# A change to a kernel

A Trainium2 kernel in raw Bass. Each change is traced through the code before it is run; then its result is given, and at the end why.

## The inputs

From the reference program:

~~~python
kernel_name = 'mk_conv_preact_d4_conv_nchw32_r2_b2d618'
~~~

The reference program's inputs, by name, type and shape:

~~~text
x: float32 [4, 32, 256, 256]
L0_conv_weight: float32 [32, 32, 3, 3]
L0_conv_bias: float32 [32]
L1_conv_weights1: float32 [32, 32, 32, 32]
L1_conv_weights2: float32 [32, 32, 32, 32]
L2_conv_conv_w: float32 [32, 32]
L2_conv_conv_b: float32 [32]
L3_conv_conv_w: float32 [1152, 201]
L3_conv_bn_gamma: float32 [1152]
L3_conv_bn_beta: float32 [1152]
L3_conv_bn_mean: float32 [1152]
L3_conv_bn_var: float32 [1152]
~~~

## The kernel

This version passes the check below. Parts that the changes do not touch are left out, as marked.

~~~python
import itertools
from contextlib import ExitStack
import concourse.bass as bass
from concourse import mybir
ALU = mybir.AluOpType
ACT = mybir.ActivationFunctionType
AX = mybir.AxisListType
F32 = mybir.dt.float32
BF16 = mybir.dt.bfloat16
F32R = mybir.dt.float32r
ds = bass.ds
B, C, H, W = 4, 32, 256, 256
P = 128
HO, WO = H // 2, W // 2
PW = WO + 2
IMG_N = (HO + 2) * PW
MODES = 32
RT = 4
NT = HO // RT
TILE = RT * WO
NPOOL = 5
KW = 52
TAPS3 = 9
FEAT = C * 3
EPS = 1e-5
NCH, CR = 8, 16
CN = CR * WO
L1PE = NT + 8 + 2
NPAIR = NT // 2
RP = 2 * RT
NBLK = HO // RP
UN = RT * PW
OUTS = [16 * (NT // 4 - (k > 1)) for k in range(4)]
ARENA = 27968
LINKS = 78
ADDS = 8 + 7
NADDS = ADDS * NPAIR
NTWO = 3 * NPAIR
MIX_AT = (0, 1, 2, 3, 8, 1, 0, 8, 2, 3, 8, 1, 4, 5, 6, 7)
MIX_DONE = (1, 0, 4, 2, 3, 7, 5, 6, 9, 8, 11, 10, 12, 14, 13, 15)
MIX_DVE = (1, 4, 7, 9, 11, 14)
MIX_POOL = (0, 2, 3, 5, 6, 8, 10, 12, 13, 15)
FR = RT + 1
FN = FR * PW
NSH = 6
MXR = 3 * 3 * 3 * WO
MXI = MXR // 3
NW5 = 15
FIRST = (20, 21, 24)
EARLY = 32
AHEAD = 2
MAXV = 127.0
MAGIC = 12582912.0
MAX_ROWS = [(i, jj) for i in range(3) for jj in range(3)]
CST = {}
# ... lines 56 to 60 left out
CST_N = _n
def shifts(radius, m, n):
    found = [(d, 2 * d + m - n + radius) for d in (-1, 0, 1)]
    found = [(d, k) for d, k in found if 0 <= k <= 2 * radius]
    return found[0][0], found[0][1], len(found)
def pool_adds(k, n):
    return n if k == 0 else 8 + n - (n >= 3)
def pool_windows(parity):
    return [(i * H // NPOOL - parity + 1) // 2 for i in range(NPOOL)]
def build(nc, x, w0, b0, w2, w2t, b2, mixw, w3a, w3b, bn, cst, out):
    with ExitStack() as ctx:
        def sb(name, n, dt=F32):
            return ctx.enter_context(nc.sbuf_tensor(name, [P, n], dt))
        def sem(name):
            return ctx.enter_context(nc.semaphore(name))
        work_at = -(-nc.sbuf_base // 32) * 32
        work = sb("work", ARENA)
        workr = nc.alloc_sbuf_tensor_at("workr", [P, ARENA], F32R, offset=work_at)
        img = sb("img", IMG_N)
        consts = sb("consts", CST_N)
        w0q = sb("w0q", 288, BF16)
        taps0 = sb("taps0", 9 * P, BF16)
        w2r = sb("w2r", P)
        w2c = sb("w2c", P)
        w5 = [sb(f"w5_{n}", 9 * P, F32R) for n in range(4)]
        bnst = sb("bnst", NT * 6)
        small = sb("small", 288)
        psum = ctx.enter_context(nc.psum_tensor("psum", [P, 8, 512], F32))
        SMALL_BANK = 6
        bn_dram = nc.dram_tensor("bn_dram", (2, 9 * P), F32, kind="Internal").ap()
        mx_dram = nc.dram_tensor("mx_dram", (HO + 1, MXR), F32, kind="Internal").ap()
        grid = img[:, :].rearrange("p (r w) -> p r w", w=PW)
        def rows(r, n, c=1, w=WO):
            return grid[:, ds(r, n), c:c + w]
        def tile4(ap):
            return ap.rearrange("p (r w) -> p r w", w=WO)
        def cs(name, p0=0, p1=P):
            return consts[p0:p1, CST[name][0]:CST[name][1]]
        def wk(off, n, p0=0, p1=P):
            return work[p0:p1, off:off + n]
        used = [0]
        def col(n=1):
            used[0] += n
            assert used[0] <= 288
            return small[:, used[0] - n:used[0]]
        mx, mn, sm, sq = col(16), col(16), col(16), col(16)
        st8, mu0, rs0, ve0, sd0, tmp4, tmp5 = col(8), col(4), col(4), col(4), col(4), col(4), col(4)
        amax2, adiag, invs, cscale = col(2), col(2), col(2), col(1)
        a0, o0 = col(4), col(4)
        mv, mom, ve, sd, rstd, tmp1, nmr, std = col(2), col(2), col(1), col(1), col(1), col(1), col(1), col(1)
        pb, bp, b0c, b2c = col(1), col(1), col(1), col(1)
        be = col(9)
        sums2 = col(34)
        sm2, sq2 = sums2[:, 0:17], sums2[:, 17:34]
# ... lines 115 to 120 left out
        def wkr(off, n):
            return workr[:, off:off + n]
        xa = [wk(4096 * k, 4096) for k in range(2)]
        junk = [wk(8192 + 2048 * k, 2048).bitcast(BF16) for k in range(2)]
        scale_row = wk(12288, 1152)
        w3_raw = [wk(16384 + 1152 * k, 1152) for k in range(2)]
        w0f = wk(18688, 288)
        w3_hi = [wkr(18976 + 1152 * k, 1152) for k in range(2)]
        w3_lo = [wkr(21280 + 1152 * k, 1152) for k in range(2)]
        q16 = work[:, 0:IMG_N // 2].bitcast(BF16)
        qgrid = q16.rearrange("p (r w) -> p r w", w=PW)
        ybuf = [wk(9360 + 2048 * k, 2048) for k in range(2)]
        tb = [wk(14300 + 512 * k, 512) for k in range(2)]
        CONV_BANKS = (6, 7, 0, 1)
        xt = wk(0, 16384)
        dft_a = wk(16384, 4096)
        ostack = wk(16384, 4096)
        rrow = wk(20480, 64)
        lrow = wk(20544, 256)
        spec = wk(20800, C * MODES)
        wr = [wk(at, 1024) for at in (21824, 22848, 23872, 24896, 16384, 17408, 18432, 19456, 26944)]
        mixed = [wk(25920 + 512 * h, 512) for h in range(2)]
# ... lines 143 to 158 left out
        TERMS = ((3, (4, 5)), (1, (6, 7)), (0, (0, 2)), (2, (1, 3)))
        pairs = img[:, :].rearrange("p (t two w) -> p t two w", two=2, w=PW)
        def tap_parts(taps, radius, quads):
            ts = taps.rearrange("p (dy dx n o) -> p dy dx n o", dy=3, dx=3, n=4)
            for m2, m1, n2, n1 in itertools.product(range(2), repeat=4):
                if 2 * m2 + m1 in quads:
                    dy, ky, ny = shifts(radius, m1, n1)
                    dx, kx, nx = shifts(radius, m2, n2)
                    yield (ts[:, dy + 1:dy + 1 + ny, dx + 1:dx + 1 + nx, 2 * n2 + n1, :], slice(64 * m2 + 32 * m1, 64 * m2 + 32 * m1 + 32),
                           slice(ky, ky + 2 * ny - 1, 2), slice(kx, kx + 2 * nx - 1, 2))
        fsp = psum[:, 4:6, :].rearrange("p a n -> p (a n)")[:, 0:25 * C].rearrange("p (ky kx o) -> p ky kx o", ky=5, kx=5)
        def urow(t, i):
            return t[:, UN * i:UN * i + UN].rearrange("p (r w) -> p r w", w=PW)
# ... lines 172 to 188 left out
        s_minmax, s_sums = sem("s_minmax"), sem("s_sums")
        s_mom0, s_mom0ps, s_var0, s_root0 = sem("s_mom0"), sem("s_mom0ps"), sem("s_var0"), sem("s_root0")
        s_amax, s_amaxps, s_adiag, s_adps = sem("s_amax"), sem("s_amaxps"), sem("s_adiag"), sem("s_adps")
        s_bnc, s_bnvar, s_bnroot, s_bnsc, s_bnd, s_bnrow, s_w3 = (
            sem("s_bnc"), sem("s_bnvar"), sem("s_bnroot"), sem("s_bnsc"), sem("s_bnd"), sem("s_bnrow"), sem("s_w3"))
        s_mx0, s_tail, s_guard = sem("s_mx0"), sem("s_tail"), sem("s_guard")
        s_pre, s_link = sem("s_pre"), sem("s_link")
        s_x = [sem(f"s_chunk{e}") for e in range(NCH)]
        s_ab, s_y, s_clip, s_q = sem("s_ab"), sem("s_y"), sem("s_clip"), sem("s_q")
        s_conv0, s_t0, s_x1 = sem("s_conv0"), sem("s_t0"), sem("s_x1")
        s_gnin, s_gnps, s_ve, s_sd, s_rstd = sem("s_gnin"), sem("s_gnps"), sem("s_ve"), sem("s_sd"), sem("s_rstd")
        s_l1pe, s_l1act, s_l1dve = sem("s_l1pe"), sem("s_l1act"), sem("s_l1dve")
        s_row, s_rowps, s_spec = sem("s_row"), sem("s_rowps"), sem("s_spec")
        s_w = [sem(f"s_mixw{k}") for k in range(9)]
        s_prodv, s_prod, s_mix, s_dup, s_ost, s_gz = sem("s_prodv"), sem("s_prod"), sem("s_mix"), sem("s_dup"), sem("s_ost"), sem("s_gz")
        s_inv, s_inva, s_invd, s_y1, s_x2 = sem("s_inv"), sem("s_inva"), sem("s_invd"), sem("s_y1"), sem("s_x2")
        s_pg, s_filt, s_fdiag, s_fsp, s_fbc, s_taps = (sem("s_pg"), sem("s_filt"), sem("s_fdiag"), sem("s_fsp"),
                                                       sem("s_fbc"), sem("s_taps"))
        s_conv2, s_x3, s_edge = sem("s_conv2"), sem("s_x3"), sem("s_edge")
# ... lines 208 to 217 left out
        s_y3, s_pd, s_acc = sem("s_y3"), sem("s_pd"), sem("s_acc")
        s_out = [sem(f"s_out{k}") for k in range(4)]
        s_held, s_res, s_ident = sem("s_held"), sem("s_res"), sem("s_ident")
        def hold(eng, s, value):
            eng.wait_ge(s, value)
            eng.sem_inc(s_held, 1)
        V, A, G, T = nc.vector, nc.scalar, nc.gpsimd, nc.tensor
        sbk = psum[:, SMALL_BANK, :]
        class Chain:
            def __init__(self, eng, s, base):
                self.eng, self.s, self.base, self.n = eng, s, base, 0
            def __call__(self, ins):
                self.n += 1
                ins.then_inc(self.s, 1)
                self.eng.wait_ge(self.s, self.base + self.n)
        def load_maxima(eng, t8, p):
            eng.dma_start(xp[p][64:91, :].bitcast(F32).rearrange("p (r w) -> p r w", w=WO),
                          mx_dram.rearrange("r (n w) -> n r w", w=WO)[:, ds(t8, RP), :]).then_inc(s_odd[p], 16)
        def swapped(d, h):
            return psum[:, (0, 1, 7, 6)[2 * h + d], 256 * h:256 * h + 256]
        def weights_in(b, c):
            k = MIX_AT[c]
            return s_w[k], 16 * (b * MIX_AT.count(k) + MIX_AT[:c + 1].count(k))
        def product(c):
            w2o = wr[MIX_AT[c]].rearrange("p (o m) -> p o m", o=2)
            return w2o, w2o, spec[:, 512 * (c // 8):512 * (c // 8) + 512].unsqueeze(1).to_broadcast([P, 2, 512])
        block = ctx.enter_context(nc.Block())
        @block.sync
        def _(sp):
# ... lines 247 to 261 left out
            for b in range(B):
                def load_chunk(b, e):
                    sp.wait_ge(s_res, b * NT + (4 * e + 4))
                    sp.dma_start(rows(1 + CR * e, CR),
                                 x[b, :, CN * e:CN * (e + 1)].rearrange("p (r w) -> p r w", w=WO)
                                 ).then_inc(s_x[e], 16)
# ... lines 268 to 273 left out
                def load_weights(c):
                    k = MIX_AT[c]
                    sp.dma_start(wr[k], mixw[:, 1024 * c:1024 * c + 1024]).then_inc(s_w[k], 16)
# ... lines 277 to 285 left out
                def load_planes(u8, k):
                    n9 = ds(u8 * PW, 9 * PW)
                    sp.dma_start(a_t[k][0:32, :], img[0:32, n9]).then_inc(s_ab3[k], 16)
                    sp.dma_start(b_t[k][0:32, PW:10 * PW], img[32:64, n9]).then_inc(s_ab3[k], 16)
                    sp.dma_start(a_t[k][64:128, :], img[0:64, n9]).then_inc(s_ab3[k], 16)
                    sp.dma_start(a_t[k][32:64, :], img[64:96, n9]).then_inc(s_ab3[k], 16)
                    sp.dma_start(b_t[k][32:64, PW:10 * PW], img[96:128, n9]).then_inc(s_ab3[k], 16)
                    sp.dma_start(b_t[k][64:128, PW:10 * PW], img[64:128, n9]).then_inc(s_ab3[k], 16)
                def load_pixels(u8, k):
                    for q in range(4):
                        for n in range(4):
                            sp.dma_start(r_t[k][32 * n:32 * n + 32, 9 * PW * q:9 * PW * (q + 1)],
                                         img[32 * q:32 * q + 32, ds(u8 * PW, 9 * PW)]).then_inc(s_inr[k], 16)
                def store(n):
                    hold(sp, s_acc, b * NADDS + (n // 2 * ADDS + pool_adds(n % 2, 8) + 8))
                    sp.dma_start(out[b, :, TILE * n:TILE * n + TILE], acc_t[n % 4]).then_inc(s_out[n % 4], 16)
# ... lines 302 to 329 left out
                for p in range(2):
                    hold(sp, s_ab3[p], b * (96 * (NPAIR // 2)) + 96 * (NPAIR // 2))
                    hold(sp, s_inr[p], b * (256 * (NPAIR // 2)) + 256 * (NPAIR // 2))
            for k in range(4):
                sp.wait_ge(s_out[k], B * OUTS[k] + 1)
            sp.wait_ge(s_tail, 16 + B * 32)
        @block.tensor
        def _(pe):
            def bank(n):
                return psum[:, n, :]
            def image_row(r):
                return img[:, r * PW + 1:r * PW + 1 + WO]
            pe.sem_inc(s_t0, 4)
            pe.wait_ge(s_const, 16 * 8)
            pe.wait_ge(s_mom0, 1)
            T.matmul(sbk[:, 0:8], cs("group"), st8, start=True, stop=True).then_inc(s_mom0ps, 1)
            pe.wait_ge(s_amax, 1)
            T.transpose(sbk[0:2, 128:256], amax2, cs("ident")).then_inc(s_amaxps, 1)
            pe.wait_ge(s_adiag, 1)
            T.matmul(sbk[:, 256:258], ones_row[0:2, :], adiag[0:2, :], start=True, stop=True).then_inc(s_adps, 1)
            def group_stats(b, g):
                pe.wait_ge(s_gnin, b * 3 + (g + 1))
                T.matmul(sbk[:, 0:2], cs("group"), mv, start=True, stop=True).then_inc(s_gnps, 1)
            for b in range(B):
                with pe.Fori(0, NCH) as e:
                    for v in range(4):
                        if v == 0:
                            pe.wait_ge(s_q, b * (NCH + 1) + e + 1)
                        if v == 3:
                            pe.wait_ge(s_q, b * (NCH + 1) + e + 2)
                        if v == 2 and b:
                            pe.wait_ge(s_pd, b * (9 * NT) + 18)
                        pe.wait_ge(s_t0, b * NT + e * 4 + (v + 1))
                        for s in range(9):
                            mm = T.matmul(bank(CONV_BANKS[v]), taps0[:, P * s:P * s + P],
                                          qgrid[:, ds(e * CR + (v * RT + s // 3), RT), s % 3:s % 3 + WO],
                                          start=(s == 0), stop=(s == 8))
                        mm.then_inc(s_conv0, 1)
                pe.wait_ge(s_x1, b * NT + (NT + 2))
                pe.wait_ge(s_w5, 16 * NW5)
                for g in range(NT):
                    if g >= 4:
                        pe.wait_ge((s_l1act, s_l1dve)[g % 2], b * (22, 18)[g % 2] + (g // 2 - 1))
                    for r in range(RT):
                        mm = T.transpose(bank(2 + g % 4)[:, P * r:P * r + P], image_row(RT * g + r + 1), cs("ident"))
                    mm.then_inc(s_l1pe, 1)
                dw = cs("dftw").rearrange("p (m f) -> p m f", m=2)
                hc = cs("dfth").rearrange("p (m s k) -> p m s k", m=2, s=2)
                av = dft_a.rearrange("p (m c s l) -> p m c s l", m=2, c=C, s=2)
                def across_rows(h):
                    pe.wait_ge(s_l1act, b * 22 + (18 + 4 * h))
                    pe.wait_ge(s_l1dve, b * 18 + 18)
                    for m1 in range(2):
                        for s in range(2):
                            mm = T.matmul(bank(h), hc[:, m1, s, :], av[:, m1, 16 * h:16 * h + 16, s, :],
                                          start=(m1 + s == 0), stop=(m1 + s == 2))
                    mm.then_inc(s_l1pe, 1)
# ... lines 387 to 409 left out
                def across_halves(i, h):
                    for d in range(2):
                        mm = T.matmul(swapped(d, h), cs("twice")[:, P * d:P * d + P],
                                      mixed[i][:, 256 * h:256 * h + 256], start=(i == 0), stop=(i == 1))
                    return mm
# ... lines 415 to 467 left out
                for g in range(NT):
                    if g % 4 == 0:
                        pe.wait_ge(s_gn3, b * NCH + (g // 4 + 1))
                    if g >= 4:
                        pe.wait_ge(s_mxr, b * NT + (g - 3))
# ... lines 473 to 483 left out
                def features(j, v):
                    p, k = divmod(v, 2)
                    hi, lo = (t[k].rearrange("p (r w) -> p r w", w=PW)[:, 1:FR, 1:WO + 1] for t in (gh, gl))
                    pe.wait_ge(s_gl, b * NT + j * 4 + (v + 1))
                    pe.wait_ge(s_shh, b * (4 * NT) + j * 16 + (4 * v + 4))
                    pe.wait_ge(s_shl, b * (2 * NT) + j * 8 + (2 * v + 2))
                    return ((0, hi, P), (0, lo, P), (1, hi, P), (2, ys[k], P), (3, xs[p][k], 93))
                def product(m, n, terms, parts):
                    for i in parts:
                        wt, ft, kr = terms[i]
                        mm = T.matmul(bank(m % 6), w5[wt][0:kr, P * n:P * n + P], ft[0:kr], start=(i == 0), stop=(i == 4))
                    return mm
                def tile(j, v, first=False):
                    terms = features(j, v)
                    if v % 2 == 0:
                        pe.wait_ge(s_odd[v // 2], b * (16 * NT // 4) + j * 16 + 16)
                    for n in range(9):
                        m = 9 * v + n
                        if first and m == 5:
                            pe.wait_ge(s_mxz, b * 8 + 8)
                            pe.wait_ge(s_mxl, b * 4 + 4)
                        pe.wait_ge(s_pd, b * (9 * NT) + j * 36 + (m + 13))
                        product(m, n, terms, range(5)).then_inc(s_y3, 1)
                tile(0, 0, first=True)
# ... lines 508 to 513 left out
        def _(act):
# ... lines 515 to 520 left out
            for b in range(B):
                for i in range(4):
                    act.wait_ge(s_xa[i % 2], b * 32 + (16 * (i // 2) + 16))
                    act.wait_ge(s_ident, b * 4 + (i + 1))
                    A.activation(junk[0], xa[i % 2], ACT.Identity, accum_out=sm[:, ds(b * 4 + i, 1)]).then_inc(s_ident, 1)
                    act.wait_ge(s_sums, b * 4 + (i + 2))
                    A.activation(junk[1], xa[i % 2], ACT.Square, accum_out=sq[:, ds(b * 4 + i, 1)]).then_inc(s_sums, 1)
            act.wait_ge(s_w3, 2)
            act.wait_ge(s_tail, 16)
# ... lines 530 to 533 left out
            def root(b, g):
                act.wait_ge(s_ve, b * 3 + (g + 1))
                A.activation(sd, ve, ACT.Sqrt, scale=-1.0).then_inc(s_sd, 1)
            for b in range(B):
                act.wait_ge(s_ab, 1)
                if b:
                    act.wait_ge(s_fmax, b * NT)
                def to_grid(e):
                    act.wait_ge(s_x[e], b * 16 + 16)
                    if e >= 2:
                        act.wait_ge(s_q, b * (NCH + 1) + (e - 1))
                    A.activation(tile4(ybuf[e % 2]), rows(1 + CR * e, CR), ACT.Identity,
                                 bias=o0[:, b:b + 1], scale=a0[:, b:b + 1]).then_inc(s_y, 1)
                for e in range(3):
                    to_grid(e)
                for e in range(NCH):
                    for v in range(4):
                        act.wait_ge(s_conv0, b * NT + (4 * e + v + 1))
                        act.wait_ge(s_x1, b * NT + (4 * e + v + 1))
                        A.activation(tb[v % 2], psum[:, CONV_BANKS[v], :], ACT.Identity, bias=b0c, scale=cscale).then_inc(s_t0, 1)
                    if e + 3 < NCH:
                        to_grid(e + 3)
                with act.Fori(0, NT // 4) as j:
                    for k in range(2):
                        act.wait_ge(s_l1pe, b * L1PE + j * 4 + (2 * k + 1))
                        A.copy(xt.rearrange("p (m r) -> p m r", r=HO)[:, :, ds(j * (4 * RT) + 2 * RT * k, RT)],
                               psum[:, 2 + 2 * k, :].rearrange("p (r m) -> p m r", r=RT)).then_inc(s_l1act, 1)
                for g, turn in ((0, 1), (2, 3), (4, 5), (5, 7), (6, 8), (7, 9)):
                    act.wait_ge(s_l1pe, b * L1PE + (NT + turn))
                    at = 2048 * (g // 2 % 2) + 1024 * (g // 4) + 512 * (g % 2)
                    A.copy(dft_a[:, at:at + 512], psum[:, 2 + g % 4, :]).then_inc(s_l1act, 1)
                    if g == 0:
                        root(b, 0)
# ... lines 567 to 572 left out
                for g in range(16):
                    act.wait_ge(s_inv, b * 16 + (g + 1))
                    A.copy(gsp[0:64, :, 0:64].rearrange("p r (m o) -> p o m r", m=2)[:, 2 * g:2 * g + 2, :, :],
                           psum[0:64, 2 + g % 4, :].rearrange("p (o m r) -> p o m r", o=2, m=2)).then_inc(s_inva, 1)
                def sums1(n, t0, tiles):
                    act.wait_ge(s_x2, b * NT + (t0 + tiles))
                    src = rows(RT * t0 + 1, RT * tiles)
                    dst = unused[:, 0:TILE * tiles].rearrange("p (r w) -> p r w", w=WO)
                    act.wait_ge(s_sum1, b * 18 + (2 * n + 1))
                    A.activation(dst, src, ACT.Identity, accum_out=sm2[:, n + 7:n + 8]).then_inc(s_sum1, 1)
                    act.wait_ge(s_sum1, b * 18 + (2 * n + 2))
                    A.activation(dst, src, ACT.Square, accum_out=sq2[:, n + 7:n + 8]).then_inc(s_sum1, 1)
                for n in range(7):
                    sums1(n, 4 * n, 4)
# ... lines 587 to 589 left out
                def high2(j, p, free=True):
                    for h in range(2):
                        act.wait_ge(s_u, b * (4 * NBLK) + j * 8 + (4 * p + 2 * h + 2))
                        if free:
                            act.wait_ge(s_conv2, b * (4 * NBLK) + j * 8 + (4 * p + 2 * h - 6))
                        half = slice(2 * UN * h, 2 * UN * h + 2 * UN)
                        A.activation(uh[p][:, half], ut[p][:, half], ACT.Identity, scale=(0.5 if h == 0 else 1.0)
                                     ).then_inc(s_uh, 1)
                def copy_third(j, p):
                    blk = 2 * j + p
                    act.wait_ge(s_conv2, b * (4 * NBLK) + (4 * blk + 2))
                    act.wait_ge(s_mid, b * (2 * NBLK) + (2 * blk + 4))
                    A.copy(third, psum[:, 6 + p, :]).then_inc(s_third, 1)
                def squares(blk):
                    act.wait_ge(s_edge, b * NBLK + (blk + 1))
                    act.wait_ge(s_sum2, b * (2 * NBLK) + 2 * blk + 1)
                    A.activation(unused[:, 0:2 * TILE].rearrange("p (r w) -> p r w", w=WO), rows(8 * blk + 1, RP), ACT.Square,
                                 accum_out=sq2[:, blk:blk + 1]).then_inc(s_sum2, 2)
                def sums(j, p):
                    blk = 2 * j + p
                    act.wait_ge(s_edge, b * NBLK + (blk + 1))
                    r8 = rows(8 * blk + 1, RP)
                    act.wait_ge(s_sum2, b * (2 * NBLK) + 2 * blk + 1)
                    A.activation(unused[:, 0:2 * TILE].rearrange("p (r w) -> p r w", w=WO), r8, ACT.Identity,
                                 accum_out=sm2[:, ds(blk, 1)]).then_inc(s_sum2, 1)
                    act.wait_ge(s_sum2, b * (2 * NBLK) + 2 * blk + 2)
                    A.activation(unused[:, 0:2 * TILE].rearrange("p (r w) -> p r w", w=WO), r8, ACT.Square,
                                 accum_out=sq2[:, ds(blk, 1)]).then_inc(s_sum2, 1)
                act.wait_ge(s_x2, b * NT + NT)
                high2(0, 0, free=False)
                act.wait_ge(s_fsp, b + 1)
                act.wait_ge(s_clear, b + 1)
                for dst, q, ky, kx in tap_parts(taps2[:, 0:9 * P], 2, (2, 3)):
                    A.activation(dst[q], fsp[q, ky, kx, :], ACT.Identity, scale=rstd[q, :]).then_inc(s_fbc, 1)
                high2(0, 1, free=False)
                copy_third(0, 0)
# ... lines 626 to 644 left out
                def record(mq, r0, r1, turn):
                    for v in (0, 2):
                        A.copy(mzq[0:r1, v, :, 1:3, :], mq[0:r1]).then_inc(s_mxz, 1)
                        A.copy(mzq[0:r1, v, :, 0, 1:WO], mq[0:r1, :, 1, 0:WO - 1]).then_inc(s_mxz, 1)
                    act.wait_ge(s_mxz, b * 8 + 4 * turn)
                    act.wait_ge(s_mxl, b * 4 + 2 * turn)
                    act.wait_ge(s_guard, b * 3 + 3)
                    act.dma_start(mx_dram[r0:r1, MXI:MXR], mz[r0:r1, :].bitcast(F32)).then_inc(s_mxd, 16)
                    act.dma_start(mx_dram[r0 + 1:r1 + 1, 0:MXI], mz[r0:r1, MXI:2 * MXI].bitcast(F32)).then_inc(s_mxd, 16)
# ... lines 654 to 659 left out
                def shifted(j, p, k):
                    act.wait_ge(s_ab3[p], b * (96 * (NPAIR // 2)) + j * 96 + 96)
                    act.wait_ge(s_gl, b * NT + j * 4 + (2 * p + k))
                    at = RT * k * PW
                    A.copy(fps[0:64, :], b_t[p][0:64, at:at + FN]).then_inc(s_b0, 1)
                    A.copy(fps[64:128, :], b_t[p][64:128, PW + at - 1:PW + at - 1 + FN]).then_inc(s_b0, 1)
                def high(j, p, k, free=True):
                    act.wait_ge(s_fmax, b * NT + j * 4 + (2 * p + k + 1))
                    if free:
                        act.wait_ge(s_y3, b * (9 * NT) + j * 36 + (18 * p + 9 * k - 9))
                    A.copy(gh[k], fps).then_inc(s_gh, 1)
                def sides(t):
                    g = t.bitcast(F32).rearrange("p (r w) -> p r w", w=PW)
                    return g[32:64, 1:FR, 0:WO], g[96:128, 0:RT, 1:WO + 1]
                def side_high(j, p, k):
                    act.wait_ge(s_gh, b * NT + j * 4 + (2 * p + k + 1))
                    left, up = sides(gh[k])
                    for dst in (xs[p][k], ys[k]):
                        A.copy(tile4(dst[0:32, :]), left).then_inc(s_shh, 1)
                        A.copy(tile4(dst[32:64, :]), up).then_inc(s_shh, 1)
                def side_low(j, p, k):
                    act.wait_ge(s_gl, b * NT + j * 4 + (2 * p + k + 1))
                    left, up = sides(gl[k])
                    A.copy(tile4(ys[k][64:96, :]), left).then_inc(s_shl, 1)
                    A.copy(tile4(ys[k][96:128, :]), up).then_inc(s_shl, 1)
                def restore(j, v):
                    act.wait_ge(s_out[v % 4], b * OUTS[v % 4] + j * 16 + (16 * (v // 4) + 1))
                    A.activation(tile4(acc_t[v % 4]), rows(j * (4 * RT) + (v * RT + 1), RT),
                                 ACT.Identity, bias=mom[:, 0:1], scale=std).then_inc(s_res, 1)
                def prepare(k):
                    shifted(0, 0, k)
                    high(0, 0, k, free=False)
                    side_high(0, 0, k)
                    side_low(0, 0, k)
# ... lines 694 to 723 left out
        def _(pool):
# ... lines 725 to 762 left out
            for b in range(B):
# ... lines 764 to 767 left out
                def transform(j, p):
                    e0, e1 = (pairs[:, ds(j * 8 + (4 * p + d), RT), 0, :] for d in range(2))
                    o0, o1 = (pairs[:, ds(j * 8 + (4 * p + d), RT), 1, :] for d in range(2))
                    for i, (x0, x1, op) in enumerate(((o0, e1, ALU.add), (e1, o0, ALU.subtract),
                                                      (e0, e1, ALU.subtract), (o1, o0, ALU.subtract))):
                        if i % 2 == 0:
                            hold(pool, s_ul, b * (2 * NBLK) + j * 4 + (2 * p + i // 2 + 1))
                        G.tensor_tensor(urow(ut[p], i), x0, x1, op).then_inc(s_u, 1)
# ... lines 776 to 783 left out
                with pool.Fori(0, NT // 4) as j:
                    for v in range(4):
                        p, k = divmod(v, 2)
                        for n in range(1, 9):
# ... lines 788 to 792 left out
                            else:
                                if k == 1 and n == 4:
                                    pool.wait_ge(s_two, b * NTWO + j * 6 + (3 * p + 6))
                                else:
                                    pool.wait_ge(s_pd, b * (9 * NT) + j * 36 + (9 * v + n + 19))
                                pool.wait_ge(s_acc, b * NADDS + j * (2 * ADDS) + (p * ADDS + pool_adds(k, n) + 7))
                            G.tensor_tensor(acc_t[v], acc_t[v], pd_t[(9 * v + n) % 6], ALU.add).then_inc(s_acc, 1)
                for v in (2, 3):
                    pool.wait_ge(s_acc, b * NADDS + (NADDS - ADDS + pool_adds(v % 2, 8) + 8))
                    pool.dma_start(out[b, :, (NT - 4 + v) * TILE:(NT - 3 + v) * TILE], acc_t[v]).then_inc(s_tail, 16)
        @block.vector
        def _(v):
            pre = Chain(v, s_pre, 0)
            v.sem_inc(s_two, 3)
            v.sem_inc(s_pd, 18)
            v.sem_inc(s_x3, 4)
            v.sem_inc(s_mid, 4)
            v.sem_inc(s_ul, 4)
            v.sem_inc(s_x1, 2)
            def rsqrt(link, r, var, root, t):
                link(V.reciprocal(r, root))
                link(V.tensor_tensor(t, r, r, ALU.mult))
                link(V.tensor_tensor(t, t, var, ALU.mult))
                link(V.tensor_scalar(t, t, -0.5, 1.5, ALU.mult, ALU.add))
                link(V.tensor_tensor(r, r, t, ALU.mult))
            v.wait_ge(s_bnc, 16)
            gamma, beta, mean, var = (bnc[:, TAPS3 * r:TAPS3 * r + TAPS3] for r in range(4))
            scale, bias = bnsc[:, 0:TAPS3], bnsc[:, TAPS3:2 * TAPS3]
            V.tensor_scalar(bnv, var, EPS, None, ALU.add).then_inc(s_bnvar, 1)
            v.wait_ge(s_bnroot, 1)
            rsqrt(pre, scale, bnv, bnr, bnt)
# ... lines 824 to 828 left out
            for b in range(B):
                for i in range(4):
                    v.wait_ge(s_xa[i % 2], b * 32 + (16 * (i // 2) + 16))
                    V.tensor_reduce(mx[:, ds(b * 4 + i, 1)], xa[i % 2], AX.X, ALU.max)
                    V.tensor_reduce(mn[:, ds(b * 4 + i, 1)], xa[i % 2], AX.X, ALU.min).then_inc(s_minmax, 1)
            v.wait_ge(s_minmax, 2 + 16)
            v.wait_ge(s_sums, 2 + 16)
            v.wait_ge(s_const, 16 * 8)
            v.wait_ge(s_fill, 4)
            def by_batch(ap):
                return ap.rearrange("p (b i) -> p b i", i=4)
            pre(V.tensor_reduce(tmp4, by_batch(mx), AX.X, ALU.max))
            pre(V.tensor_reduce(tmp5, by_batch(mn), AX.X, ALU.min))
            pre(V.tensor_reduce(st8[:, 0:4], by_batch(sm), AX.X, ALU.add))
            V.tensor_reduce(st8[:, 4:8], by_batch(sq), AX.X, ALU.add).then_inc(s_mom0, 1)
            v.wait_ge(s_mom0ps, 1)
            pre(V.tensor_copy(mu0, sbk[:, 0:4]))
            pre(V.tensor_tensor(ve0, mu0, mu0, ALU.mult))
            pre(V.tensor_tensor(ve0, sbk[:, 4:8], ve0, ALU.subtract))
            V.tensor_scalar(ve0, ve0, 0.0, EPS, ALU.max, ALU.add).then_inc(s_var0, 1)
            v.wait_ge(s_root0, 1)
            rsqrt(pre, rs0, ve0, sd0, a0)
# ... lines 851 to 854 left out
            pre(V.tensor_reduce(amax2[:, 0:1], tmp4, AX.X, ALU.max))
            V.tensor_reduce(amax2[:, 1:2], w0f, AX.X, ALU.max, apply_absolute_value=True).then_inc(s_amax, 1)
            v.wait_ge(s_amaxps, 1)
            pre(V.tensor_reduce(tmp1[0:2, :], sbk[0:2, 128:256], AX.X, ALU.max))
            V.tensor_scalar(adiag[0:2, :], cs("ident", 0, 2)[:, 0:2], tmp1[0:2, :], None, ALU.mult).then_inc(s_adiag, 1)
            v.wait_ge(s_adps, 1)
            pre(V.tensor_copy(amax2, sbk[:, 256:258]))
# ... lines 862 to 874 left out
                ins = V.tensor_copy(dst[q], wq[q, ky, kx, :])
            pre(ins)
            V.memset(sm2[:, 16:17], 0.0)
            pre(V.memset(sq2[:, 16:17], EPS * HO * WO))
            v.wait_ge(s_mx0, 16)
            for b in range(B):
                link = Chain(v, s_link, b * LINKS)
                def norm_start(g):
                    if g == 0:
                        link(V.bn_aggr(mv, bnst[:, :]))
                        link(V.tensor_scalar(tmp1, mv[:, 1:2], EPS, None, ALU.add))
                        link(V.scalar_tensor_tensor(out=mv[:, 1:2], in0=mv[:, 0:1], scalar=mv[:, 0:1], in1=tmp1,
                                                    op0=ALU.mult, op1=ALU.add))
                        V.tensor_scalar(mv, mv, float(HO * WO), None, ALU.mult).then_inc(s_gnin, 1)
                    else:
                        V.tensor_reduce(mv, small_sums[:, :, (7 if g == 1 else 0):17], AX.X, ALU.add).then_inc(s_gnin, 1)
                def norm_var(g):
                    v.wait_ge(s_gnps, b * 3 + (g + 1))
                    link(V.tensor_copy(mom, sbk[:, 0:2]))
                    link(V.scalar_tensor_tensor(out=tmp1, in0=mom[:, 0:1], scalar=mom[:, 0:1], in1=mom[:, 1:2],
                                                op0=ALU.mult, op1=ALU.subtract))
                    V.tensor_scalar(ve, tmp1, 4.0, -4.0 * EPS, ALU.mult, ALU.min).then_inc(s_ve, 1)
                def norm_root(g):
                    v.wait_ge(s_sd, b * 3 + (g + 1))
                    link(V.reciprocal(nmr, sd))
                    link(V.scalar_tensor_tensor(out=tmp1, in0=nmr, scalar=nmr[:, 0:1], in1=ve, op0=ALU.mult, op1=ALU.mult))
                    link(V.scalar_tensor_tensor(out=rstd, in0=tmp1, scalar=3.0, in1=nmr, op0=ALU.add, op1=ALU.mult))
                def group_norm(g):
                    norm_start(g)
                    norm_var(g)
                    norm_root(g)
                V.memset(qgrid[:, (HO + 1 if b else 0):HO + 2:HO + 1, :], 0.0)
                V.memset(qgrid[:, (1 + AHEAD * CR if b else 1):HO + 1, 0:PW:PW - 1], 0.0)
                def quantise(e, b=b):
                    v.wait_ge(s_y, b * NCH + (e + 1))
                    V.tensor_scalar(ybuf[e % 2], ybuf[e % 2], MAXV, -MAXV, ALU.min, ALU.max).then_inc(s_clip, 1)
                    v.wait_ge(s_clip, b * NCH + (e + 1))
                    V.tensor_scalar(qgrid[:, 1 + CR * e:1 + CR * (e + 1), 1:WO + 1], tile4(ybuf[e % 2]),
                                    MAGIC, MAGIC, ALU.add, ALU.subtract).then_inc(s_q, 1)
                for e in range(AHEAD if b else 0, 3):
                    quantise(e)
                for e in range(NCH):
                    for n in range(4 * e, 4 * e + 4):
                        r = rows(n * RT + 1, RT)
                        v.wait_ge(s_t0, b * NT + (n + 5))
                        V.tensor_tensor(r, tile4(tb[n % 2]), r, ALU.add).then_inc(s_x1, 1)
                        v.wait_ge(s_x1, b * NT + (n + 3))
                        V.bn_stats(bnst[:, 6 * n:6 * n + 6], r).then_inc(s_link, 1)
                    if e + 3 < NCH:
                        quantise(e + 3)
                        if e + 3 == NCH - 1:
                            v.sem_inc(s_q, 1)
                hold(v, s_acc, b * NADDS + 8)
                hold(v, s_w5, 16 * NW5)
                link.n += NT
                hold(v, s_link, link.base + link.n)
                with v.Fori(0, NT // 4) as j:
                    for k in range(2):
                        v.wait_ge(s_l1pe, b * L1PE + j * 4 + (2 * k + 2))
                        V.tensor_copy(xt.rearrange("p (m r) -> p m r", r=HO)[:, :, ds(j * (4 * RT) + (2 * RT * k + RT), RT)],
                                      psum[:, 3 + 2 * k, :].rearrange("p (r m) -> p m r", r=RT)).then_inc(s_l1dve, 1)
                def spectrum_rows(g, turn):
                    v.wait_ge(s_l1pe, b * L1PE + (NT + turn))
                    at = 2048 * (g // 2) + 512
                    V.tensor_copy(dft_a[:, at:at + 512], psum[:, 2 + g, :]).then_inc(s_l1dve, 1)
                norm_start(0)
                norm_var(0)
                norm_root(0)
                link(V.tensor_tensor(tmp1, mom[:, 0:1], rstd, ALU.mult))
                link(V.tensor_scalar(lrow[0:C, 0:128], ones_row[0:C, :], rstd[0:C, :], None, ALU.mult))
                V.tensor_scalar(lrow[0:C, 128:256], cs("dcmask", 0, C), tmp1[0:C, :], None, ALU.mult).then_inc(s_row, 1)
                spectrum_rows(1, 2)
                spectrum_rows(3, 4)
                v.wait_ge(s_rowps, b + 1)
                link(V.tensor_copy(rrow, sbk[:, 64:128]))
                def spectrum(h):
                    v.wait_ge(s_l1pe, b * L1PE + (NT + 6 + 4 * h))
                    sp3 = spec[:, 512 * h:512 * h + 512].rearrange("p (l c) -> p c l", c=16)
                    link(V.tensor_tensor(sp3, psum[:, h, :].rearrange("p (c l) -> p c l", l=MODES),
                                         rrow[:, 16 * h:16 * h + 16].unsqueeze(2).to_broadcast([P, 16, MODES]), ALU.mult))
                    V.tensor_tensor(sp3[:, :, 0], sp3[:, :, 0], rrow[:, C + 16 * h:C + 16 * h + 16], ALU.subtract
                                    ).then_inc(s_spec, 1)
                for n, c in enumerate(MIX_DONE):
# ... lines 958 to 966 left out
                    V.tensor_reduce(mixed[c // 8][:, 64 * (c % 8):64 * (c % 8) + 64],
                                    wr[MIX_AT[c]].rearrange("p (n i) -> p n i", i=16), AX.X, ALU.add).then_inc(s_mix, 1)
                v.wait_ge(s_dup, b * 2 + 2)
                for d in range(2):
# ... lines 971 to 985 left out
                def add_wave(j, k):
                    r = rows(j * (8 * RT) + (k * RT + 1), RT)
                    v.wait_ge(s_y1, b * NT + (j * 8 + (k + 1)))
                    V.tensor_tensor(r, tile4(psum[:, 2 + k % 4, :]), r, ALU.add).then_inc(s_x2, 1)
                def pool_width(j, l):
                    v.wait_ge(s_x2, b * NT + (j * 8 + 8))
                    return V.tensor_reduce(win[:, ds(j * 32 + HO * l, 32)],
                                           grid[:, ds(j * 32 + 1, 32), 1 + even[l]:1 + odd[l] + KW // 2], AX.X, ALU.add)
# ... lines 994 to 1011 left out
                def pool_height(q, kk, h0):
                    return V.tensor_reduce(p25[q, 5 * kk:5 * kk + 5], wins[q, :, h0:h0 + KW // 2], AX.X, ALU.add)
# ... lines 1014 to 1023 left out
                V.tensor_tensor(pb, mq, rstd, ALU.mult)
                V.tensor_scalar(pg, p25, rstd, None, ALU.mult).then_inc(s_pg, 1)
                def low2(j, p, halves=(0, 1)):
                    for h in halves:
                        hi, lo, t = (x[p][:, 2 * UN * h:2 * UN * h + 2 * UN] for x in (uh, ul, ut))
                        v.wait_ge(s_uh, b * (2 * NBLK) + (4 * j + 2 * p + h + 1))
                        if h == 0:
                            V.scalar_tensor_tensor(out=lo, in0=t, scalar=0.5, in1=hi.bitcast(F32),
                                                   op0=ALU.mult, op1=ALU.subtract).then_inc(s_ul, 1)
                        else:
                            V.tensor_tensor(lo, t, hi.bitcast(F32), ALU.subtract).then_inc(s_ul, 1)
# ... lines 1035 to 1052 left out
                def split_taps(k):
                    link(V.tensor_copy(hi[k], raw[k]))
                    V.tensor_tensor(lo[k], raw[k], hi[k].bitcast(F32), ALU.subtract).then_inc(s_taps, 1)
# ... lines 1056 to 1115 left out
                def record_low(mq, r1, turn):
                    v.wait_ge(s_mxz, b * 8 + 4 * turn)
                    V.tensor_tensor(mzq[0:r1, 1, :, 1:3, :], mq[0:r1], mzq[0:r1, 0, :, 1:3, :].bitcast(F32), ALU.subtract
                                    ).then_inc(s_mxl, 1)
                    V.tensor_tensor(mzq[0:r1, 1, :, 0, 1:WO], mq[0:r1, :, 1, 0:WO - 1],
                                    mzq[0:r1, 0, :, 0, 1:WO].bitcast(F32), ALU.subtract).then_inc(s_mxl, 1)
                def front(j, p, k, step):
                    base = b * NT + j * 4 + 2 * p + k
                    at = RT * k * PW
                    if step == 0:
                        v.wait_ge(s_b0, b * (2 * NT) + j * 8 + (4 * p + 2 * k + 2))
                        V.tensor_tensor(fps, fps, b_t[p][:, PW + at:PW + at + FN], ALU.max).then_inc(s_half, 1)
                    if step == 1:
                        v.wait_ge(s_half, base + 1)
                        V.tensor_tensor(fps, fps, a_t[p][:, at:at + FN], ALU.max).then_inc(s_fmax, 1)
                    if step == 2:
                        v.wait_ge(s_gh, base + 1)
                        V.tensor_tensor(gl[k], fps, gh[k].bitcast(F32), ALU.subtract).then_inc(s_gl, 1)
                for n in range(NT):
# ... lines 1135 to 1142 left out
                def pair(j, p, more=True, first=False, ahead=False):
                    rv = r_t[p].rearrange("p (q r w) -> p q r w", q=4, w=PW)
                    v.wait_ge(s_inr[p], b * (128 * NPAIR) + j * 256 + 256)
                    for m in range(18):
# ... lines 1147 to 1159 left out
                        V.scalar_tensor_tensor(
                            out=tile4(pd_t[m % 6]), in0=tile4(psum[:, m % 6, :]), scalar=0.0,
                            in1=rv[:, q, y0:y0 + RT, x0:x0 + WO], op0=ALU.max, op1=ALU.mult).then_inc(s_pd, 1)
                        if m == 14:
                            v.wait_ge(s_pd, b * (9 * NT) + j * 36 + (18 * p + 32))
                            V.tensor_tensor(pd_t[13 % 6], pd_t[12 % 6], pd_t[13 % 6], ALU.add).then_inc(s_two, 1)
                        if n == 2:
                            v.wait_ge(s_pd, b * (9 * NT) + j * 36 + (18 * p + 9 * k + 20))
                            two = pd_t[(9 * k + 1) % 6]
                            V.tensor_tensor(two, pd_t[(9 * k) % 6], two, ALU.add).then_inc(s_two, 1)
# ... lines 1170 to 1193 left out
def _tables():
    import numpy as np
    t = np.zeros((P, CST_N), np.float64)
    def put(name, a):
        t[0:a.shape[0], CST[name][0]:CST[name][1]] = a
# ... lines 1199 to 1214 left out
    put("phase", np.concatenate([np.tile(even, (64, 1)), np.tile(odd, (64, 1))]))
# ... lines 1216 to 1218 left out
    put("idftw", np.tile(np.concatenate([np.cos(a), np.sin(a)]), (2, 1)))
# ... lines 1220 to 1244 left out
def kernel(x, L0_conv_weight, L0_conv_bias, L1_conv_weights1, L1_conv_weights2, L2_conv_conv_w, L2_conv_conv_b,
# ... lines 1246 to 1249 left out
    def tiled(a, n):
        return np.tile(np.asarray(a), n)
    xj = np.asarray(x).reshape(B, C, HO, 2, WO, 2).transpose(0, 5, 3, 1, 2, 4).reshape(B, P, HO * WO)
    w0 = np.tile(np.asarray(L0_conv_weight).transpose(1, 2, 3, 0).reshape(C, 9 * C), (4, 1))
    w2 = np.tile(np.asarray(L2_conv_conv_w).transpose(1, 0), (4, 4))
    w2t = np.tile(np.asarray(L2_conv_conv_w), (1, 4))
    b0 = np.tile(np.asarray(L0_conv_bias).reshape(C, 1), (4, 1))
    b2 = np.tile(np.asarray(L2_conv_conv_b).reshape(C, 1), (4, 1))
    mw = np.concatenate([np.asarray(L1_conv_weights1), np.asarray(L1_conv_weights2)], 2)
    mw = mw.reshape(2, 16, 2, 16, 2 * MODES, MODES).transpose(2, 4, 0, 3, 5, 1).reshape(P, 16 * C * MODES)
    def columns(a):
        return a.reshape(a.shape[0], C, TAPS3, 2, 2).transpose(0, 2, 4, 3, 1).reshape(a.shape[0], -1)
# ... lines 1262 to 1270 left out
    for name, a in ins.items():
        a = np.ascontiguousarray(a)
        arrays[f"in_{name}"] = a
        args.append(nc.dram_tensor(f"in_{name}", a.shape, mybir.dt.from_np(a.dtype), kind="ExternalInput").ap())
    args.append(nc.dram_tensor("out_x", (B, P, HO * WO), F32, kind="ExternalOutput").ap())
# ... lines 1276 to 1279 left out
~~~

## The check

Each version is built for the chip and then run in the instruction-level simulator with its race detector on. The run must end, and the outputs must be finite and agree with the reference within bounds. A version can fail by a data race, a semaphore race, a deadlock, NaN or inf, wrong values, a read of memory that it has not written, or a refusal by the build. The simulator fills memory that was never written with NaN and refuses most reads of bytes that still belong to an earlier tile.

## Change 1, to the kernel above

~~~diff
--- before.py
+++ after.py
@@ -32,7 +32,7 @@
 UN = RT * PW
 OUTS = [16 * (NT // 4 - (k > 1)) for k in range(4)]
 ARENA = 27968
-LINKS = 78
+LINKS = 44
 ADDS = 8 + 7
 NADDS = ADDS * NPAIR
 NTWO = 3 * NPAIR
@@ -83,7 +83,7 @@
         w2r = sb("w2r", P)
         w2c = sb("w2c", P)
         w5 = [sb(f"w5_{n}", 9 * P, F32R) for n in range(4)]
-        bnst = sb("bnst", NT * 6)
+        bnst = sb("bnst", NT)
         small = sb("small", 288)
         psum = ctx.enter_context(nc.psum_tensor("psum", [P, 8, 512], F32))
         SMALL_BANK = 6
@@ -130,7 +130,7 @@
         q16 = work[:, 0:IMG_N // 2].bitcast(BF16)
         qgrid = q16.rearrange("p (r w) -> p r w", w=PW)
         ybuf = [wk(9360 + 2048 * k, 2048) for k in range(2)]
-        tb = [wk(14300 + 512 * k, 512) for k in range(2)]
+        sqjunk = wk(14300, 2048)
         CONV_BANKS = (6, 7, 0, 1)
         xt = wk(0, 16384)
         dft_a = wk(16384, 4096)
@@ -195,7 +195,7 @@
         s_pre, s_link = sem("s_pre"), sem("s_link")
         s_x = [sem(f"s_chunk{e}") for e in range(NCH)]
         s_ab, s_y, s_clip, s_q = sem("s_ab"), sem("s_y"), sem("s_clip"), sem("s_q")
-        s_conv0, s_t0, s_x1 = sem("s_conv0"), sem("s_t0"), sem("s_x1")
+        s_conv0, s_xb, s_x1, s_sq0 = sem("s_conv0"), sem("s_xb"), sem("s_x1"), sem("s_sq0")
         s_gnin, s_gnps, s_ve, s_sd, s_rstd = sem("s_gnin"), sem("s_gnps"), sem("s_ve"), sem("s_sd"), sem("s_rstd")
         s_l1pe, s_l1act, s_l1dve = sem("s_l1pe"), sem("s_l1act"), sem("s_l1dve")
         s_row, s_rowps, s_spec = sem("s_row"), sem("s_rowps"), sem("s_spec")
@@ -339,7 +339,6 @@
                 return psum[:, n, :]
             def image_row(r):
                 return img[:, r * PW + 1:r * PW + 1 + WO]
-            pe.sem_inc(s_t0, 4)
             pe.wait_ge(s_const, 16 * 8)
             pe.wait_ge(s_mom0, 1)
             T.matmul(sbk[:, 0:8], cs("group"), st8, start=True, stop=True).then_inc(s_mom0ps, 1)
@@ -357,15 +356,15 @@
                             pe.wait_ge(s_q, b * (NCH + 1) + e + 1)
                         if v == 3:
                             pe.wait_ge(s_q, b * (NCH + 1) + e + 2)
-                        if v == 2 and b:
-                            pe.wait_ge(s_pd, b * (9 * NT) + 18)
-                        pe.wait_ge(s_t0, b * NT + e * 4 + (v + 1))
+                        if v >= 2 and b:
+                            pe.wait_ge(s_pd, b * (9 * NT) + 11 + v)
+                        pe.wait_ge(s_x1, b * NT + e * 4 + (v + 1))
                         for s in range(9):
                             mm = T.matmul(bank(CONV_BANKS[v]), taps0[:, P * s:P * s + P],
                                           qgrid[:, ds(e * CR + (v * RT + s // 3), RT), s % 3:s % 3 + WO],
                                           start=(s == 0), stop=(s == 8))
                         mm.then_inc(s_conv0, 1)
-                pe.wait_ge(s_x1, b * NT + (NT + 2))
+                pe.wait_ge(s_x1, b * NT + (NT + 4))
                 pe.wait_ge(s_w5, 16 * NW5)
                 for g in range(NT):
                     if g >= 4:
@@ -544,15 +543,22 @@
                         act.wait_ge(s_q, b * (NCH + 1) + (e - 1))
                     A.activation(tile4(ybuf[e % 2]), rows(1 + CR * e, CR), ACT.Identity,
                                  bias=o0[:, b:b + 1], scale=a0[:, b:b + 1]).then_inc(s_y, 1)
+                def add_bias(e):
+                    chunk = rows(1 + CR * e, CR)
+                    A.activation(chunk, chunk, ACT.Identity, bias=b0c, scale=1.0).then_inc(s_xb, 1)
+                def squares0(e):
+                    act.wait_ge(s_x1, b * NT + (4 * e + 8))
+                    if b + e:
+                        act.wait_ge(s_sq0, b * NCH + e)
+                    A.activation(tile4(sqjunk), rows(1 + CR * e, CR), ACT.Square, accum_out=sq2[:, 8 + e:9 + e]).then_inc(s_sq0, 1)
                 for e in range(3):
                     to_grid(e)
+                    add_bias(e)
                 for e in range(NCH):
-                    for v in range(4):
-                        act.wait_ge(s_conv0, b * NT + (4 * e + v + 1))
-                        act.wait_ge(s_x1, b * NT + (4 * e + v + 1))
-                        A.activation(tb[v % 2], psum[:, CONV_BANKS[v], :], ACT.Identity, bias=b0c, scale=cscale).then_inc(s_t0, 1)
                     if e + 3 < NCH:
                         to_grid(e + 3)
+                        add_bias(e + 3)
+                    squares0(e)
                 with act.Fori(0, NT // 4) as j:
                     for k in range(2):
                         act.wait_ge(s_l1pe, b * L1PE + j * 4 + (2 * k + 1))
@@ -808,7 +814,7 @@
             v.sem_inc(s_x3, 4)
             v.sem_inc(s_mid, 4)
             v.sem_inc(s_ul, 4)
-            v.sem_inc(s_x1, 2)
+            v.sem_inc(s_x1, 4)
             def rsqrt(link, r, var, root, t):
                 link(V.reciprocal(r, root))
                 link(V.tensor_tensor(t, r, r, ALU.mult))
@@ -881,11 +887,9 @@
                 link = Chain(v, s_link, b * LINKS)
                 def norm_start(g):
                     if g == 0:
-                        link(V.bn_aggr(mv, bnst[:, :]))
-                        link(V.tensor_scalar(tmp1, mv[:, 1:2], EPS, None, ALU.add))
-                        link(V.scalar_tensor_tensor(out=mv[:, 1:2], in0=mv[:, 0:1], scalar=mv[:, 0:1], in1=tmp1,
-                                                    op0=ALU.mult, op1=ALU.add))
-                        V.tensor_scalar(mv, mv, float(HO * WO), None, ALU.mult).then_inc(s_gnin, 1)
+                        link(V.tensor_reduce(mv[:, 0:1], bnst[:, 0:NT], AX.X, ALU.add))
+                        v.wait_ge(s_sq0, b * NCH + NCH)
+                        V.tensor_reduce(mv[:, 1:2], sq2[:, 8:17], AX.X, ALU.add).then_inc(s_gnin, 1)
                     else:
                         V.tensor_reduce(mv, small_sums[:, :, (7 if g == 1 else 0):17], AX.X, ALU.add).then_inc(s_gnin, 1)
                 def norm_var(g):
@@ -914,20 +918,18 @@
                 for e in range(AHEAD if b else 0, 3):
                     quantise(e)
                 for e in range(NCH):
+                    v.wait_ge(s_xb, b * NCH + (e + 1))
                     for n in range(4 * e, 4 * e + 4):
                         r = rows(n * RT + 1, RT)
-                        v.wait_ge(s_t0, b * NT + (n + 5))
-                        V.tensor_tensor(r, tile4(tb[n % 2]), r, ALU.add).then_inc(s_x1, 1)
-                        v.wait_ge(s_x1, b * NT + (n + 3))
-                        V.bn_stats(bnst[:, 6 * n:6 * n + 6], r).then_inc(s_link, 1)
+                        v.wait_ge(s_conv0, b * NT + (n + 1))
+                        V.scalar_tensor_tensor(out=r, in0=tile4(psum[:, CONV_BANKS[n % 4], :]), scalar=cscale, in1=r,
+                                               op0=ALU.mult, op1=ALU.add, accum_out=bnst[:, n:n + 1]).then_inc(s_x1, 1)
                     if e + 3 < NCH:
                         quantise(e + 3)
                         if e + 3 == NCH - 1:
                             v.sem_inc(s_q, 1)
                 hold(v, s_acc, b * NADDS + 8)
                 hold(v, s_w5, 16 * NW5)
-                link.n += NT
-                hold(v, s_link, link.base + link.n)
                 with v.Fori(0, NT // 4) as j:
                     for k in range(2):
                         v.wait_ge(s_l1pe, b * L1PE + j * 4 + (2 * k + 2))
~~~

### Trace

1. The hunks, in order.
- `LINKS` 78 to 44; `bnst` from `NT * 6` to `NT` columns.
- `tb` (work 14300 to 15324) becomes `sqjunk = wk(14300, 2048)`, work 14300 to 16348.
- `s_t0` goes; `s_xb` and `s_sq0` arrive.
- PE: `pe.sem_inc(s_t0, 4)` goes. The `s_pd` wait becomes `11 + v` for v >= 2, the tile wait moves to `s_x1`, and the wait before the transposes becomes `NT + 4`.
- ACT: the `tb` drain of PSUM goes; `add_bias` (in place on `img`) and `squares0` (into `sqjunk` and `sq2`) arrive.
- V: `s_x1` is primed with 4. `norm_start(0)` sums `bnst` and `sq2[:, 8:17]`. The tile add becomes one `scalar_tensor_tensor` from PSUM with `accum_out`. The `link.n += NT` line and its hold on `s_link` go.

2. Does `LINKS` balance? The removed items are 32 `bn_stats` increments and three linked operations, and one linked reduce is added: 78 - 32 - 3 + 1 = 44. The chain base for each batch is right.

3. `s_x1` counts: primed with 4, so tile n of batch b lifts it to 32b + n + 5. PE at e = 0 needs 1 to 4, which the priming covers. At e = 1, v = 0 it needs 5, reached when V has read tile 0, the previous content of bank 6. At e = 7, v = 3 it needs 32, which is tile 27 read, the previous use of bank 1. Bank reuse is ordered.

4. Is `s_pd` at `11 + v` too low for banks 0 and 1? `s_pd` is primed with 18, so b * 288 + 13 means all products but five were read. The last tile uses m = 27 to 35 in bank m % 6; m = 30 is the last in bank 0, with five products after it, and m = 31 the last in bank 1, with four. 13 and 14 are exact, and banks 6 and 7 are not product banks.

5. Deadlock, first trips. ACT runs `to_grid(0)`, bias, `to_grid(1)`, bias, then `to_grid(2)` on `s_q` >= 1. V quantises 0 to 2 first and meets it. ACT then runs `to_grid(3)` on `s_q` >= 2, and `squares0(0)` on `s_x1` >= 8. V chunk 0 needs `s_xb` >= 1 and `s_conv0` 1 to 4; PE needs `s_q` 1 and 2. V ends at 8. Next, `quantise(3)` needs `s_y` >= 4, already issued before `squares0(0)`. Middle trip: ACT e = 3 runs `to_grid(6)` on `s_q` >= 5, which V gives by `quantise(4)` after chunk 1. Last: e = 7, v = 3 needs `s_q` >= 9, met by eight quantises plus `v.sem_inc(s_q, 1)`. No cycle appears.

6. `add_bias` overwrites rows that `to_grid` has just read, both on ACT: a read followed by a write. V reads the biased rows after `v.wait_ge(s_xb, b * NCH + (e + 1))`, and `squares0(e)` reads them after `s_x1` >= 32b + 4e + 8, which is chunk e complete. The sum x + b0 + cscale * conv is the same value as before.

7. Operands of the new V instruction: one tensor in PSUM, one in SBUF, and a `[P, 1]` scalar; the skill allows at most one tensor input from PSUM. In `norm_start(0)`, `bnst` is read after V waited on `s_l1pe`, which PE gave after `s_x1` reached `NT + 4`, so all 32 columns have landed. `sq2[:, 8:16]` waits on `s_sq0` = 8b + 8, and column 16 holds `EPS * HO * WO`. The statistic is N * (E[x^2] + EPS), as before.

8. `sqjunk` against its neighbours in `work`. `ybuf` ends at 13456 and `qgrid` at 8450; `w3_raw` starts at 16384. The last-phase tiles of the preceding batch are in lines left out, so that overlap cannot be judged. But `xt = wk(0, 16384)` covers all of 14300 to 16348. What orders the last `squares0` before the first writes into `xt`?

9. Writers of `xt`: ACT `A.copy(xt...)`, which follows `squares0(7)` on ACT, and V `V.tensor_copy(xt...)`. V's first one, j = 0 and k = 0, writes columns m * 128 + 4 to m * 128 + 7 for m = 0 to 127. At m = 112 that is work 14340 to 14343, inside `sqjunk`.

10. Waits before that V write, batch 0: `hold(v, s_acc, 8)`, met by Pool; `hold(v, s_w5, 240)`, met by DMA; `v.wait_ge(s_l1pe, 2)`. PE gives those two after `pe.wait_ge(s_x1, 36)` and `s_w5`; for g < 4 there is no wait on ACT. `squares0(7)` waits `s_x1` >= 4 * 7 + 8 = 36, the same value. So ACT's last square and PE's first transposes are released by the same V increment, and V's copy follows PE without reference to ACT.

11. Could an indirect chain close it? `s_sq0` is waited on by V only in `norm_start(0)`, written after the `Fori` over `xt`, and by ACT itself at the next `squares0`. `s_l1act` is needed by PE only from g = 4. Neither precedes V's first copy. The old `tb` had no such gap: V itself waited on `s_t0` and consumed each `tb` before writing `xt`. Here ACT writes `sqjunk` for 2048 elements while V may write `xt` in the same bytes. It is also a value risk, because a late square would replace transposed data.

12. Weighing: counts, bank reuse and arithmetic hold up. The fault is two writes of work 14340 and similar bytes, by ACT `squares0(7)` and V's first `xt` copy, with no semaphore between them. It arises in batch 0 already and on every schedule lacks an ordering edge; wrong values would only be a consequence. The forecast is a data race.

Verdict before the run: it fails with a data race (chance of passing: 5 in 100).

### Result

The version failed with a data race.

~~~text
RaceCondition: Single-core race (core 0)
WRITE(work) without proper synchronization with prior op WRITE(work) which is Activation instruction #60, but this WRITE is only synchronized with Activation instructions through #59.
Prior Instruction I-9482 : ACT Activation wait:S[s_sq0]>=7 out=[dt.float32@work_set+14300:[[27968, 128], [1, 2048]], dt.float32@small_set+166:[[288, 128], [1, 1]]] in=[dt.float32@img_set+14691:[[16900, 128], [130, 16], [1, 128]], 0, 1, 0] func=ActivationFunctionType.Square  update:S[s_sq0]++1
Current Instruction I-9493 : ACT TensorCopy out=[dt.float32@work_set:R[Activation_tmp_9498][[27968, 128], [128, 128], [1, 4]]] in=[dt.float32@psum_set+1024:[[4096, 128], [1, 128], [128, 4]]]  update:S[s_l1act]++1
~~~

## Why change 1 failed

Another version passed the same check. Against the failing version:

~~~diff
--- before.py
+++ after.py
@@ -130,7 +130,7 @@
         q16 = work[:, 0:IMG_N // 2].bitcast(BF16)
         qgrid = q16.rearrange("p (r w) -> p r w", w=PW)
         ybuf = [wk(9360 + 2048 * k, 2048) for k in range(2)]
-        sqjunk = wk(14300, 2048)
+        sqjunk = wk(25920, 1024).bitcast(BF16)
         CONV_BANKS = (6, 7, 0, 1)
         xt = wk(0, 16384)
         dft_a = wk(16384, 4096)
~~~

The race is a same-engine write after write on `work`. Prior I-9482 is `squares0(7)`: its `wait:S[s_sq0]>=7` fits b = 0, e = 7, and it writes `sqjunk`, words 14300 to 16347. Current I-9493 is ACT's first `A.copy(xt...)`, reading bank 2 (offset 1024). For m = 112 it writes 14336 to 14339.

Before that copy ACT waits only for `s_l1pe` >= 1. PE gives it after `s_x1` >= 36, the value that also releases `squares0(7)`. Nothing before that copy waits for `s_sq0` >= 8 (V's wait for it in `norm_start(0)` comes later), so ACT is synchronised only through #59. The deciding rule comes from the message: issue order on ACT does not count as synchronisation between these two writes.

The passing version's `sqjunk = wk(25920, 1024).bitcast(BF16)` holds the 2048 results in words 25920 to 26943, outside `xt` and `dft_a`. It shares them with `mixed`, which V writes after its `s_sq0` wait in `norm_start(0)`. That cures the overlap.

For the ACT pair the Trainium skill gives ScalarE a strict FIFO queue. V's `xt` copy in the same bytes is equally unordered, and the skill calls unsynchronised access by two engines a real hazard, so the result on a chip could be wrong (not run).

The trace in hindsight. Steps 8 to 11 decided it: `sqjunk` lies inside `xt`, and `squares0(7)` and PE's transposes are both released at `s_x1` = 36. The cause is right, but the reported pair is not the one named.

Step 12: "by ACT `squares0(7)` and V's first `xt` copy" names V; the message names ACT's own `A.copy`. Step 9 set that copy aside with "which follows `squares0(7)` on ACT", and issue order was not enough for the checker.

The V pair is also unordered by the printed waits, and the passing version lacks it too. The old kernel ordered both copies: V's add waited for `s_t0`, and `s_x1` >= `NT + 2` gated PE. Step 8 left overlaps with earlier tiles open; the message does not settle them.

To carry over. When a scratch output is moved or enlarged inside a shared arena, find the next writer of those bytes on every engine, its own included, and look for a wait on the scratch instruction's completion before that write.
